# A change to a kernel

A Trainium2 kernel in raw Bass. Each change is traced through the code before it is run; then its result is given, and at the end why.

## The inputs

From the reference program:

~~~python
kernel_name = 'mk_xattn_ffn_d1_seqx_r4_4ab581'
~~~

The reference program's inputs, by name, type and shape:

~~~text
x: float32 [64, 128, 256]
ctx_1024: float32 [64, 128, 256]
L0_xattn_Wq: float32 [256, 256]
L0_xattn_bq: float32 [256]
L0_xattn_Wk: float32 [256, 256]
L0_xattn_bk: float32 [256]
L0_xattn_Wv: float32 [256, 256]
L0_xattn_bv: float32 [256]
L0_ffn_Wg: float32 [16, 256]
L0_ffn_W1: float32 [16, 256, 256]
L0_ffn_b1: float32 [16, 256]
L0_ffn_W2: float32 [16, 256, 256]
L0_ffn_b2: float32 [16, 256]
L0_ffn_W3: float32 [16, 256, 256]
L0_ffn_b3: float32 [16, 256]
~~~

## The kernel

This version passes the check below. Parts that the changes do not touch are left out, as marked.

~~~python
from contextlib import ExitStack
import concourse.bass as bass
from concourse import mybir
F32 = mybir.dt.float32
F16 = mybir.dt.float16
I32 = mybir.dt.int32
ALU = mybir.AluOpType
ACT = mybir.ActivationFunctionType
AX_X = mybir.AxisListType.X
P = 128
GB = 4
TB = 2
WS = 32.0
EPS = 1e-5
TOPK, NGRP, TOPG, ROUTE_SCALE = 4, 4, 2, 2.5
NOWHERE = 40000.0
SENTINEL = 9.0
STAGES = 4
def xattn_moe_kernel(nc, x, ctxT, wqkv, qk_bias, bv, wgT, wexpT, b13, b2, out):
    B, S, D = x.shape
    NE = b2.shape[0]
    DC = D // P
    T = B * S
    NB = T // P
    NG = NB // GB
    GT = GB * P
    EG = NE // NGRP
    W13 = 2 * D
    WE = DC * W13 + DC * D
    TR = TB * P
    NT = T * TOPK // TR + NE
    REG = T + TR
    ROW = 2 * D + 4 * NE
    W_AT, TO_AT = D, D + NE
    SCORE_SCALE = 1.0 / (float(D) ** 0.5)
    assert S == P and DC == 2 and NG % 2 == 0 and NG >= 2 * STAGES and NE == NG and NT % 2 == 0 and NE == 16
    x_rows = x.rearrange("(g b) s d -> g s b d", b=GB)
    rows_dram = nc.dram_tensor("expert_rows", [NE * REG + TR, ROW // 2], I32).ap()
    x2_dram = nc.dram_tensor("x2_rows", [T, D], F32).ap()
    y_dram = nc.dram_tensor("y_rows", [T * TOPK, D], F32).ap()
    x2_rows = x2_dram.rearrange("(g b s) d -> g s b d", b=GB, s=P)
    with ExitStack() as stack:
        def sb(name, shape, dt=F32):
            return stack.enter_context(nc.sbuf_tensor(name, shape, dt))
        def sem(name):
            return stack.enter_context(nc.semaphore(name))
        banks = [stack.enter_context(nc.psum_tensor(f"bank{i}", [P, 512], F32)) for i in range(8)]
# ... lines 48 to 52 left out
        ps_xt = banks[0:2]
# ... lines 54 to 57 left out
        before = sb("before", [P, P], F16)
        ones16 = sb("ones16", [P, P], F16)
        half = sb("half", [P, GB])
# ... lines 61 to 77 left out
        cin = sb("cin", [P, 2, DC, GT])
        xn = sb("xn", [P, GB, D])
        stat = sb("stat", [P, GB, 6])
        mv = sb("mv", [P, GB, 4])
        veps = sb("veps", [P, GB])
        rstd = sb("rstd", [P, GB])
        stat2 = sb("stat2", [P, GB, 6])
        mv2 = sb("mv2", [P, GB, 4])
        veps2 = sb("veps2", [P, GB])
        rstd2 = sb("rstd2", [P, GB])
        cT = sb("cT", [P, 2, DC, GT], F16)
        xT = sb("xT", [P, 2, DC, GT], F16)
        qT = sb("qT", [P, 2, DC, GT])
        kv = sb("kv", [P, 2, 2, DC * GT])
# ... lines 92 to 146 left out
        wt = sb("wt", [P, 2, TB, 2])
        y_to = sb("y_to", [P, 2, TB], I32)
        xt = cin[:, 1].rearrange("p c t -> p (c t)").bitcast(F16).rearrange("p (q h c t) -> p q h c t", q=2, h=2, c=DC)
# ... lines 150 to 154 left out
        CB = 2
        NC = NB // CB
# ... lines 157 to 161 left out
        small_in = sem("small_in")
        const_ok, setup_ok, w_ok = sem("const_ok"), sem("setup_ok"), sem("w_ok")
        b2_ok, b2_scaled = sem("b2_ok"), sem("b2_scaled")
        x_in, c_in, e_in = ([sem(f"{n}{k}") for k in range(2)] for n in ("x_in", "c_in", "e_in"))
        x2_out, rows_out = ([sem(f"{n}{k}") for k in range(2)] for n in ("x2_out", "rows_out"))
        stat_ok, mv_ok, veps_ok, rstd_ok = sem("stat_ok"), sem("mv_ok"), sem("veps_ok"), sem("rstd_ok")
        xn_ok = sem("xn_ok")
        c_hi, c_lo, x_turned, x_hi, x_lo = sem("c_hi"), sem("c_lo"), sem("x_turned"), sem("x_hi"), sem("x_lo")
        k_done, k_ok, v_done, v_ok, q_done, q_ok = sem("k_done"), sem("k_ok"), sem("v_done"), sem("v_ok"), sem("q_done"), sem("q_ok")
        e_hi, e_lo = sem("e_hi"), sem("e_lo")
        score_done, smax_ok, nmax_ok, prob_ok = sem("score_done"), sem("smax_ok"), sem("nmax_ok"), sem("prob_ok")
        rinv_ok, p_turned, p_ok, att_done, x2_ok = sem("rinv_ok"), sem("p_turned"), sem("p_ok"), sem("att_done"), sem("x2_ok")
        stat2_ok, mv2_ok, veps2_ok, rstd2_ok = sem("stat2_ok"), sem("mv2_ok"), sem("veps2_ok"), sem("rstd2_ok")
        x2n_ok, row_hi, row_lo = sem("x2n_ok"), sem("row_hi"), sem("row_lo")
# ... lines 176 to 179 left out
        wt_ok = sem("wt_ok")
        t_turned, xt_ok, h_done, silu_ok, hid_ok = sem("t_turned"), sem("xt_ok"), sem("h_done"), sem("silu_ok"), sem("hid_ok")
        h_hi, h_lo, y_done, ysum_ok, yw_ok, to_ok = sem("h_hi"), sem("h_lo"), sem("y_done"), sem("ysum_ok"), sem("yw_ok"), sem("to_ok")
# ... lines 183 to 187 left out
        SEL_AT, READ_AT, ROUTE_OPS = 18, 30, 33
        def wait(eng, s, value):
            if isinstance(value, int) and value <= 0:
                return
            eng.wait_ge(s, value)
        def arrived(eng, sems, g, par, per=16):
            eng.wait_ge(sems[par], per * (g // 2 + 1) if isinstance(g, int) else (per // 2) * (g - par) + per)
        def settled(eng, sems, g, par, per=16):
            if isinstance(g, int):
                wait(eng, sems[par], per * (g // 2))
            else:
                eng.wait_ge(sems[par], (per // 2) * (g - par))
        def pipeline(eng, step):
            def run(t, odd):
                def at(s, f):
                    if not isinstance(t, int) or 0 <= t - s < NG:
                        f(t - s, (odd + s) % 2)
                step(at)
            for t in range(STAGES):
                run(t, t % 2)
            with eng.Fori(STAGES // 2, NG // 2) as i:
                run(2 * i, 0)
                run(2 * i + 1, 1)
            for t in range(NG, NG + STAGES - 1):
                run(t, t % 2)
        def tiles(eng, first, body, last=None):
            for j in range(first):
                body(j, j % 2)
            with eng.Fori(first // 2, NT // 2) as i:
                body(2 * i, 0)
                body(2 * i + 1, 1)
        block = stack.enter_context(nc.Block())
        @block.sync
        def _(sp):
# ... lines 222 to 227 left out
            def load(g, par):
                wait(sp, c_lo, DC * (g - 1))
                sp.dma_start(cin[:, par], ctxT[g]).then_inc(c_in[par], 16)
                wait(sp, x2_ok, GB * (g - 1))
                sp.dma_start(xin[:, par], x_rows[g]).then_inc(x_in[par], 16)
                wait(sp, e_lo, g - 1)
                sp.dma_start(stage[:, par], wexpT[g]).then_inc(e_in[par], 16)
                if isinstance(g, int) and g == 1:
                    sp.wait_ge(setup_ok, 1)
                    for b in range(TB):
                        sp.dma_start(rows_dram[NE * REG + b * P:NE * REG + (b + 1) * P, :], pad_row[:, :].bitcast(I32)).then_inc(spare_in, 16)
            def store(g, par):
                sp.wait_ge(x2_ok, GB * (g + 1))
                sp.dma_start(x2_rows[g], x2[:, par]).then_inc(x2_out[par], 16)
            def step(at):
                at(0, load)
                at(1, store)
# ... lines 245 to 256 left out
            def load_tile(j, par):
                row = sp.value_load(tile_row[0:1, bass.ds(j, 1)], min_val=0, max_val=NE * REG)
                wait(sp, t_turned, j - 1)
                wait(sp, wt_ok, j - 1)
                sp.dma_start(rows_i[:, par, 0:TB], rows_dram[bass.ds(row, TR), :].rearrange("(b p) w -> p b w", p=P)).then_inc(t_in[par], 16)
            tiles(sp, 2, load_tile)
            def load_sum(n, par):
                if isinstance(n, int) and n == 0:
                    for k in range(2):
                        sp.wait_ge(y_out[k], 16 * TB * NT // 2)
                wait(sp, part_ok, n - 1)
                sp.dma_start(y4[par].rearrange("p b k d -> p b (k d)"), y_dram[bass.ds(n * (CB * P * TOPK), CB * P * TOPK), :]
                             .rearrange("(b p k) d -> p b (k d)", b=CB, k=TOPK)).then_inc(y_in[par], 16)
                wait(sp, res_ok, n - 1)
                sp.dma_start(x2r[:, par], x2_dram[bass.ds(n * (CB * P), CB * P), :].rearrange("(b p) d -> p b d", p=P)).then_inc(x2_in[par], 16)
# ... lines 272 to 277 left out
        def _(pool):
            n = [0]
            def const(ins):
                n[0] += 1
                ins.then_inc(const_ok, 1)
# ... lines 283 to 302 left out
            const(pool.tensor_scalar(first_row[:, :], first_row[:, :], float(REG), 1.0, ALU.mult, ALU.add))
            pool.wait_ge(const_ok, n[0])
            pool.tensor_copy(ident16[:, :], ident[:, :]).then_inc(setup_ok, 1)
            def carry(k):
                wait(pool, carried, k)
                pool.tensor_tensor(pool_carrier[:, :], half[:, 0:1], half[:, 1:2], ALU.add).then_inc(carried, 1)
            def power(g, par):
                pool.wait_ge(veps_ok, g + 1)
                pool.tensor_tensor(rstd[:, :], veps[:, :], half[:, :], ALU.pow).then_inc(rstd_ok, 1)
            def power2(g, par):
                pool.wait_ge(veps2_ok, g + 1)
                pool.tensor_tensor(rstd2[:, :], veps2[:, :], half[:, :], ALU.pow).then_inc(rstd2_ok, 1)
            def scatter(g, par):
                pool.wait_ge(route, ROUTE_OPS * (g + 1))
                pool.wait_ge(row_lo, g + 1)
                carry(g)
                for b in range(GB):
                    for k in range(TOPK):
                        pool.indirect_dma_start(rows_dram, bass.IndirectOffsetOnAxis(ap=row_at[:, par, b, k:k + 1], axis=0),
                                                rows_i[:, par, b], None).then_inc(rows_out[par], 16)
            def step(at):
                at(0, power)
                at(2, power2)
                at(3, scatter)
            pipeline(pool, step)
            pool.wait_ge(pad_ok, 1)
            for e in range(NE):
                for b in range(TB):
                    pool.indirect_dma_start(rows_dram, bass.IndirectOffsetOnAxis(ap=pad_idx[:, e, b:b + 1], axis=0),
                                            pad_row[:, :].bitcast(I32), None).then_inc(pad_in, 16)
            def send(j, par):
                pool.wait_ge(to_ok, j + 1)
                pool.wait_ge(yw_ok, TB * (j + 1))
                carry(j + NG)
                for b in range(TB):
                    pool.indirect_dma_start(y_dram, bass.IndirectOffsetOnAxis(ap=y_to[:, par, b:b + 1], axis=0),
                                            yw[:, par, b], None, bounds_check=T * TOPK - 1, oob_is_err=False).then_inc(y_out[par], 16)
            tiles(pool, 0, send)
            for par in range(2):
                pool.wait_ge(y_out[par], 16 * TB * NT // 2)
        @block.scalar
        def _(act):
            act.wait_ge(small_in, 16 * 5)
            act.mul(whi[:, :, :, :], wraw, WS).then_inc(w_ok, 1)
            act.mul(wg_hi[:, :, :], wg_raw[:, :, :], WS).then_inc(w_ok, 1)
            def split_c(g, par):
                arrived(act, c_in, g, par)
                for c in range(DC):
                    wait(act, v_done, 2 * g)
                    act.copy(cT[:, 0, c], cin[:, par, c]).then_inc(c_hi, 1)
            def split_e(g, par):
                arrived(act, e_in, g, par)
                act.mul(wexp[:, bass.ds(g, 1), 0, :].rearrange("p a w -> p (a w)"), stage[:, par], WS).then_inc(e_hi, 1)
            def split_x(g, par):
                for c in range(DC):
                    act.wait_ge(x_turned, DC * g + c + 1)
                    wait(act, q_done, DC * g)
                    act.copy(xT[:, 0, c], ps_turn[c][:, :]).then_inc(x_hi, 1)
            def projections(g, par):
                for c in range(DC):
                    act.wait_ge(k_done, DC * g + c + 1)
                    wait(act, score_done, g - 1)
                    act.activation(kT[:, par, c], ps_proj[c][:, :], ACT.Identity, bias=qkb[:, 1, c:c + 1], scale=1.0 / WS).then_inc(k_ok, 1)
                for c in range(DC):
                    act.wait_ge(q_done, DC * g + c + 1)
                    act.activation(qT[:, par, c], ps_proj[c][:, :], ACT.Identity, bias=qkb[:, 0, c:c + 1], scale=1.0 / WS).then_inc(q_ok, 1)
            def exponentials(g, par):
                act.wait_ge(nmax_ok, g + 1)
                wait(act, p_turned, g)
                wait(act, rinv_ok, g)
                for b in range(GB):
                    act.activation(prob[:, b], ps_score[:, b * P:(b + 1) * P], ACT.Exp, bias=nmax[:, b:b + 1],
                                   scale=SCORE_SCALE, accum_out=psums[:, b:b + 1]).then_inc(prob_ok, 1)
            def copy_p(g, par):
                act.wait_ge(p_turned, g + 1)
                wait(act, att_done, 2 * g)
                act.copy(pT[:, :, :], ps_prob[:, :].rearrange("p (b q) -> p b q", b=GB)).then_inc(p_ok, 1)
            def row_halves(g, par):
                act.wait_ge(x2n_ok, g + 1)
                settled(act, rows_out, g, par, 16 * GB * TOPK)
                act.copy(rows[:, par, :, 0:D], x2n[:, :, :]).then_inc(row_hi, 1)
            def copy_x2T(g, par):
                for h in range(2):
                    act.wait_ge(x2_turned, 2 * g + h + 1)
                    wait(act, gate_done, g)
                    act.copy(x2T[:, :, :, h * 2 * P:(h + 1) * 2 * P],
                             ps_turn[h][:, :].bitcast(F16).rearrange("p (h c t) -> p h c t", h=2, c=DC)).then_inc(x2T_ok, 1)
            def gate(g, par):
                act.wait_ge(gate_done, g + 1)
                wait(act, route, ROUTE_OPS * (g - 1) + SEL_AT)
                act.activation(gexp[:, :, :], ps_prob[:, 0:GB * NE].rearrange("p (b e) -> p b e", b=GB), ACT.Exp,
                               scale=-1.0 / WS).then_inc(gexp_ok, 1)
            def step(at):
                at(0, split_c)
                at(1, exponentials)
                at(2, row_halves)
                at(0, split_x)
                at(1, copy_p)
                at(2, copy_x2T)
                at(2, gate)
                at(0, split_e)
                at(0, projections)
# ... lines 405 to 407 left out
            act.wait_ge(table_ok, 1)
            def hidden(j, par):
                e = act.value_load(tile_exp[0:1, bass.ds(j, 1)], min_val=0, max_val=NE - 1)
                act.wait_ge(h_done, j + 1)
                wait(act, hid_ok, DC * (j - 1))
                for c in range(DC):
                    act.activation(silu[:, par, c], ps_h1[par][:, c * TR:(c + 1) * TR], ACT.Silu,
                                   bias=b13s[:, 0, c, bass.ds(e, 1)], scale=1.0 / WS).then_inc(silu_ok, 1)
                act.wait_ge(hid_ok, DC * (j + 1))
                wait(act, y_done, j - 1)
                act.copy(hT[:, par, 0], hid[:, par]).then_inc(h_hi, 1)
            def weigh(j, par):
                act.wait_ge(ysum_ok, j + 1)
                settled(act, y_out, j, par, 16 * TB)
                for b in range(TB):
                    act.mul(yw[:, par, b], ysum[:, par, b], wt[:, par, b, 0:1]).then_inc(yw_ok, 1)
# ... lines 424 to 432 left out
            def store(n, par):
                act.wait_ge(res_ok, n + 1)
                act.dma_start(out.rearrange("b s d -> (b s) d")[bass.ds(n * (CB * P), CB * P), :].rearrange("(b p) d -> p b d", p=P),
                              res[:, par]).then_inc(res_out[par], 16)
# ... lines 437 to 442 left out
        def _(dve):
# ... lines 444 to 449 left out
            dve.wait_ge(w_ok, 3)
            dve.tensor_scalar(b13s[:, 1], b13s[:, 1], WS, None, ALU.mult).then_inc(w_ok, 1)
            for lo_, raw_, hi_ in ((wlo, wraw, whi),):
                dve.scalar_tensor_tensor(out=lo_[:, :, :, :].rearrange("p n c f -> p (n c f)"),
                                         in0=raw_.rearrange("p n c f -> p (n c f)"), scalar=WS,
                                         in1=hi_[:, :, :, :].rearrange("p n c f -> p (n c f)"),
                                         op0=ALU.mult, op1=ALU.subtract).then_inc(w_ok, 1)
            dve.scalar_tensor_tensor(out=wg_lo[:, :, :].rearrange("p c e -> p (c e)"), in0=wg_raw[:, :, :].rearrange("p c e -> p (c e)"),
                                     scalar=WS, in1=wg_hi[:, :, :].rearrange("p c e -> p (c e)"),
                                     op0=ALU.mult, op1=ALU.subtract).then_inc(w_ok, 1)
            dve.wait_ge(setup_ok, 1)
            dve.tensor_copy(next_row[:, :], first_row[:, :]).then_inc(w_ok, 1)
            def moments(st, m, veps_, m_ok, v_ok, g):
                dve.tensor_tensor(m[:, :, 1], st[:, :, 1], st[:, :, 4], ALU.subtract).then_inc(m_ok, 1)
                dve.scalar_tensor_tensor(out=m[:, :, 2], in0=st[:, :, 2], scalar=EPS * D, in1=st[:, :, 5],
                                         op0=ALU.add, op1=ALU.add).then_inc(m_ok, 1)
                dve.wait_ge(m_ok, 4 * g + 2)
                dve.scalar_tensor_tensor(out=m[:, :, 0], in0=m[:, :, 1], scalar=0.5, in1=st[:, :, 4],
                                         op0=ALU.mult, op1=ALU.add).then_inc(m_ok, 1)
                dve.scalar_tensor_tensor(out=m[:, :, 3], in0=m[:, :, 1], scalar=0.25, in1=m[:, :, 1],
                                         op0=ALU.mult, op1=ALU.mult).then_inc(m_ok, 1)
                dve.wait_ge(m_ok, 4 * g + 4)
                dve.scalar_tensor_tensor(out=veps_[:, :], in0=m[:, :, 2], scalar=1.0 / D, in1=m[:, :, 3],
                                         op0=ALU.mult, op1=ALU.add).then_inc(v_ok, 1)
            def stats(g, par):
                arrived(dve, x_in, g, par)
                for b in range(GB):
                    dve.bn_stats(stat[:, b], xin[:, par, b]).then_inc(stat_ok, 1)
                dve.wait_ge(stat_ok, GB * (g + 1))
                moments(stat, mv, veps, mv_ok, veps_ok, g)
            def split_c(g, par):
                for c in range(DC):
                    dve.wait_ge(c_hi, DC * g + c + 1)
                    dve.tensor_tensor(cT[:, 1, c], cin[:, par, c], cT[:, 0, c], ALU.subtract).then_inc(c_lo, 1)
            def norm(g, par):
                dve.wait_ge(rstd_ok, g + 1)
                wait(dve, x_turned, DC * g)
                for b in range(GB):
                    last = dve.tensor_scalar(xn[:, b], xin[:, par, b], mv[:, b, 0:1], rstd[:, b:b + 1],
                                             ALU.subtract, ALU.mult)
                last.then_inc(xn_ok, 1)
            def split_x(g, par):
                for c in range(DC):
                    dve.wait_ge(x_hi, DC * g + c + 1)
                    dve.tensor_tensor(xT[:, 1, c], ps_turn[c][:, :], xT[:, 0, c], ALU.subtract).then_inc(x_lo, 1)
            def split_e(g, par):
                dve.wait_ge(e_hi, g + 1)
                dve.scalar_tensor_tensor(out=wexp[:, bass.ds(g, 1), 1, :].rearrange("p a w -> p (a w)"), in0=stage[:, par], scalar=WS,
                                         in1=wexp[:, bass.ds(g, 1), 0, :].rearrange("p a w -> p (a w)"),
                                         op0=ALU.mult, op1=ALU.subtract).then_inc(e_lo, 1)
            def values(g, par):
                for c in range(2):
                    dve.wait_ge(v_done, 2 * g + c + 1)
                    wait(dve, att_done, 2 * (g - 1))
                    dve.scalar_tensor_tensor(out=vv[:, par, 2 * c:2 * c + 2], in0=ps_proj[c][:, :].rearrange("p (b f) -> p b f", b=2),
                                             scalar=1.0 / WS, in1=bv_all[:, :].rearrange("p (a f) -> p a f", a=1).broadcast_to([P, 2, D]),
                                             op0=ALU.mult, op1=ALU.add).then_inc(v_ok, 1)
            def maxima(g, par):
                dve.wait_ge(score_done, g + 1)
                dve.tensor_reduce(smax[:, :], ps_score[:, :].rearrange("p (b k) -> p b k", b=GB), AX_X, ALU.max).then_inc(smax_ok, 1)
                dve.wait_ge(smax_ok, g + 1)
                wait(dve, prob_ok, GB * g)
                dve.tensor_scalar(nmax[:, :], smax[:, :], -SCORE_SCALE, None, ALU.mult).then_inc(nmax_ok, 1)
            def residual(g, par):
                dve.wait_ge(prob_ok, GB * (g + 1))
                dve.reciprocal(rinv[:, :], psums[:, :]).then_inc(rinv_ok, 1)
                dve.wait_ge(rinv_ok, g + 1)
                settled(dve, x2_out, g, par)
                for b in range(GB):
                    dve.wait_ge(att_done, 2 * g + b // 2 + 1)
                    dve.scalar_tensor_tensor(out=x2[:, par, b], in0=ps_att[b // 2][:, (b % 2) * D:(b % 2 + 1) * D],
                                             scalar=rinv[:, b:b + 1], in1=xin[:, par, b],
                                             op0=ALU.mult, op1=ALU.add).then_inc(x2_ok, 1)
            def stats2(g, par):
                dve.wait_ge(x2_ok, GB * (g + 1))
                for b in range(GB):
                    dve.bn_stats(stat2[:, b], x2[:, par, b]).then_inc(stat2_ok, 1)
                dve.wait_ge(stat2_ok, GB * (g + 1))
                moments(stat2, mv2, veps2, mv2_ok, veps2_ok, g)
            def norm2(g, par):
                dve.wait_ge(rstd2_ok, g + 1)
                wait(dve, row_hi, g)
                for b in range(GB):
                    last = dve.tensor_scalar(x2n[:, b], x2[:, par, b], mv2[:, b, 0:1], rstd2[:, b:b + 1],
                                             ALU.subtract, ALU.mult)
                last.then_inc(x2n_ok, 1)
            def row_halves(g, par):
                dve.wait_ge(row_hi, g + 1)
                dve.tensor_tensor(rows[:, par, :, D:2 * D], x2n[:, :, :], rows[:, par, :, 0:D], ALU.subtract).then_inc(row_lo, 1)
            n = [0]
            def seq(ins):
                n[0] += 1
                return ins.then_inc(route, 1)
            def settle(g):
                dve.wait_ge(route, ROUTE_OPS * g + n[0])
            def over(ap, k):
                return ap
# ... lines 547 to 570 left out
                def spread(t):
                    return t[:, :, :].rearrange("p b (g a) -> p b g a", a=1).broadcast_to([P, GB, NGRP, EG])
# ... lines 573 to 609 left out
            def place(g, par):
# ... lines 611 to 622 left out
                settle(g)
                settled(dve, rows_out, g, par, 16 * GB * TOPK)
                seq(dve.tensor_scalar(row_at[:, par], top_key[:, :, 0:TOPK], -1.0, None, ALU.add))
                assert n[0] == ROUTE_OPS, n[0]
            def step(at):
                at(0, stats)
                at(1, maxima)
                at(0, split_c)
                at(2, stats2)
                at(0, norm)
                at(2, norm2)
                at(2, row_halves)
                at(0, split_x)
                at(1, residual)
                at(3, choose)
                at(0, values)
                at(0, split_e)
                at(3, place)
            pipeline(dve, step)
            n[0] = 0
            def tab(ins):
                n[0] += 1
                ins.then_inc(table, 1)
                dve.wait_ge(table, n[0])
            dve.wait_ge(route, ROUTE_OPS * NG)
            dve.tensor_tensor(pad_idx[:, :, :], pad_at[:, :, :], next_row[:, :].rearrange("p (e a) -> p e a", a=1)
                              .broadcast_to([P, NE, TB]), ALU.add).then_inc(pad_ok, 1)
            tab(dve.tensor_tensor(cnt[:, :], next_row[0:1, :], first_row[0:1, :], ALU.subtract))
            tab(dve.tensor_scalar(cnt_i[:, :], cnt[:, :], float(TR - 1), None, ALU.add))
# ... lines 652 to 665 left out
            tab(dve.scalar_tensor_tensor(out=tile_b, in0=tile_r, scalar=float(TR), in1=tile_s, op0=ALU.mult, op1=ALU.add))
            tab(dve.tensor_scalar(tile_row, tile_b, float(NE * REG), None, ALU.min))
            dve.tensor_scalar(tile_exp, tile_e, float(NE - 1), None, ALU.min).then_inc(table_ok, 1)
            dve.wait_ge(table_ok, 1)
            dve.wait_ge(b2_scaled, 1)
            def copy_xt(j, par):
                e = dve.value_load(tile_exp[0:1, bass.ds(j, 1)], min_val=0, max_val=NE - 1)
                arrived(dve, t_in, j, par)
                wait(dve, yw_ok, TB * (j - 1))
                wait(dve, to_ok, j - 1)
                dve.tensor_copy(wt[:, par], tin_f[:, par, :, W_AT:W_AT + 2 * NE].rearrange("p b (s e) -> p b s e", e=NE)
                                [:, :, :, bass.ds(e, 1)].rearrange("p b s a -> p b (s a)")).then_inc(wt_ok, 1)
                dve.wait_ge(t_turned, j + 1)
                wait(dve, h_done, j - 1)
                dve.tensor_copy(xt[:, par], ps_xt[par][:, :].bitcast(F16).rearrange("p (h c t) -> p h c t", h=2, c=DC)).then_inc(xt_ok, 1)
            def hidden(j, par):
                e = dve.value_load(tile_exp[0:1, bass.ds(j, 1)], min_val=0, max_val=NE - 1)
                for c in range(DC):
                    dve.wait_ge(silu_ok, DC * j + c + 1)
                    if c == 0:
                        wait(dve, h_hi, j - 1)
                    dve.scalar_tensor_tensor(out=hid[:, par, c], in0=ps_h3[par][:, c * TR:(c + 1) * TR],
                                             scalar=b13s[:, 1, c, bass.ds(e, 1)], in1=silu[:, par, c],
                                             op0=ALU.add, op1=ALU.mult).then_inc(hid_ok, 1)
            def low(j, par):
                dve.wait_ge(h_hi, j + 1)
                dve.tensor_tensor(hT[:, par, 1], hid[:, par], hT[:, par, 0], ALU.subtract).then_inc(h_lo, 1)
            def results(j, par):
                e = dve.value_load(tile_exp[0:1, bass.ds(j, 1)], min_val=0, max_val=NE - 1)
                dve.wait_ge(y_done, j + 1)
                wait(dve, yw_ok, TB * (j - 1))
                dve.tensor_tensor(ysum[:, par], ps_y[par][:, :].rearrange("p (b d) -> p b d", b=TB),
                                  b2all[:, bass.ds(e, 1), :].broadcast_to([P, TB, D]), ALU.add).then_inc(ysum_ok, 1)
                settled(dve, y_out, j, par, 16 * TB)
                dve.tensor_copy(y_to[:, par], wt[:, par, :, 1]).then_inc(to_ok, 1)
            copy_xt(0, 0)
            copy_xt(1, 1)
            hidden(0, 0)
            low(0, 0)
            hidden(1, 1)
            low(1, 1)
            results(0, 0)
            with dve.Fori(1, NT // 2) as i:
                for k in range(2):
                    copy_xt(2 * i + k, k)
                    hidden(2 * i + k, k)
                    low(2 * i + k, k)
                    results(2 * i + k - 1, 1 - k)
            results(NT - 1, 1)
            def last_sum(n, par):
                arrived(dve, y_in, n, par)
                wait(dve, part1_ok, n)
                dve.tensor_tensor(part, y4[par][:, :, 0:2], y4[par][:, :, 2:4], ALU.add).then_inc(part_ok, 1)
                dve.wait_ge(part_ok, n + 1)
                wait(dve, res_ok, n)
                dve.tensor_tensor(part1, part[:, :, 0, :], part[:, :, 1, :], ALU.add).then_inc(part1_ok, 1)
                dve.wait_ge(part1_ok, n + 1)
                arrived(dve, x2_in, n, par)
                settled(dve, res_out, n, par)
                dve.tensor_tensor(res[:, par], part1, x2r[:, par], ALU.add).then_inc(res_ok, 1)
            for n_ in range(2):
                last_sum(n_, n_)
# ... lines 728 to 731 left out
        def _(pe):
            pe.wait_ge(setup_ok, 1)
            pe.wait_ge(w_ok, 7)
            PASSES = ((0, 0), (0, 1), (1, 0))
            W = (whi, wlo)
            G = (wg_hi, wg_lo)
            def product(out_ap, pairs):
                for k, (lhs, rhs) in enumerate(pairs):
                    last = pe.matmul(out_ap, lhs, rhs, start=(k == 0), stop=(k == len(pairs) - 1))
                return last
            def scores(g, par):
                pe.wait_ge(q_ok, DC * (g + 1))
                pe.wait_ge(k_ok, DC * (g + 1))
                wait(pe, prob_ok, GB * g)
                wait(pe, route, ROUTE_OPS * (g - 3) + READ_AT)
                for b in range(GB):
                    t = slice(b * P, (b + 1) * P)
                    last = product(ps_score[:, t], [(qT[:, par, c, t], kT[:, par, c, t]) for c in range(DC)])
                last.then_inc(score_done, 1)
            def turn_p(g, par):
                pe.wait_ge(prob_ok, GB * (g + 1))
                wait(pe, p_ok, g)
                wait(pe, gexp_ok, g - 1)
                for b in range(GB):
                    last = pe.transpose(ps_prob[:, b * P:(b + 1) * P], prob[:, b], ident[:, :])
                last.then_inc(p_turned, 1)
            def attend(g, par):
                pe.wait_ge(p_ok, g + 1)
                pe.wait_ge(v_ok, 2 * (g + 1))
                wait(pe, x2_ok, GB * g)
                for b in range(GB):
                    last = product(ps_att[b // 2][:, (b % 2) * D:(b % 2 + 1) * D], [(pT[:, b], vv[:, par, b])])
                    if b % 2:
                        last.then_inc(att_done, 1)
            def turn_x2(g, par):
                pe.wait_ge(row_hi, g + 1)
                pe.wait_ge(row_lo, g + 1)
                for h in range(2):
                    wait(pe, x_lo, DC * (g + 2) + h + 1 if not isinstance(g, int) else min(DC * (g + 2) + h + 1, DC * NG))
                    v = ps_turn[h][:, :].bitcast(F16).rearrange("p (h c t) -> p h c t", h=2, c=DC)
                    for b in range(2):
                        for a in range(2):
                            for c in range(DC):
                                last = pe.transpose(v[:, a, c, b * P:(b + 1) * P],
                                                    rows[:, par, 2 * h + b, a * D + c * P:a * D + (c + 1) * P], ident16[:, :])
                    last.then_inc(x2_turned, 1)
            def gate(g, par):
                pe.wait_ge(x2T_ok, 2 * (g + 1))
                wait(pe, p_ok, g + 2 if not isinstance(g, int) else min(g + 2, NG))
                for b in range(GB):
                    last = product(ps_prob[:, b * NE:(b + 1) * NE],
                                   [(x2T[:, a, c, b * P:(b + 1) * P], G[w][:, c]) for c in range(DC) for a, w in PASSES])
                last.then_inc(gate_done, 1)
            def turn_x(g, par):
                pe.wait_ge(xn_ok, g + 1)
                for c in range(DC):
                    wait(pe, x2T_ok, 2 * (g - 3) + c + 1)
                    wait(pe, x_lo, DC * (g - 1) + c + 1)
                    for b in range(GB):
                        last = pe.transpose(ps_turn[c][:, b * P:(b + 1) * P], xn[:, b, c * P:(c + 1) * P], ident[:, :])
                    last.then_inc(x_turned, 1)
            def project_kv(g, par):
                for f in range(DC):
                    pe.wait_ge(c_lo, DC * (g + 1))
                    wait(pe, q_ok, DC * (g - 1) + f + 1)
                    product(ps_proj[f][:, :], [(W[w][:, 1, c, f * P:(f + 1) * P], cT[:, a, c])
                                               for c in range(DC) for a, w in PASSES]).then_inc(k_done, 1)
                for h in range(2):
                    pe.wait_ge(k_ok, DC * g + h + 1)
                    for b in (2 * h, 2 * h + 1):
                        last = product(ps_proj[h][:, (b % 2) * D:(b % 2 + 1) * D],
                                       [(cT[:, a, c, b * P:(b + 1) * P], W[w][:, 2, c]) for c in range(DC) for a, w in PASSES])
                    last.then_inc(v_done, 1)
            def project_q(g, par):
                pe.wait_ge(x_lo, DC * (g + 1))
                for f in range(DC):
                    pe.wait_ge(v_ok, 2 * g + f + 1)
                    product(ps_proj[f][:, :], [(W[w][:, 0, c, f * P:(f + 1) * P], xT[:, a, c])
                                               for c in range(DC) for a, w in PASSES]).then_inc(q_done, 1)
            def ranks(g, par):
                pe.wait_ge(route, ROUTE_OPS * g + SEL_AT)
                wait(pe, prob_ok, GB * (g + 3) if not isinstance(g, int) else GB * min(g + 3, NG))
                pe.matmul(ps_rank, before[:, :], sel[:, :, 0:NE], start=True, stop=False, skip_group_check=True)
                for b in range(GB - 1):
                    pe.matmul(ps_rank[:, (b + 1) * NE:], ones16[:, :], sel[:, b:b + 1, 0:NE].broadcast_to([P, GB - 1 - b, NE]),
                              start=False, stop=(b == GB - 2), skip_group_check=True)
                for b in range(GB):
                    last = pe.matmul(ps_total, ones16[:, :], sel[:, b, 0:NE], start=(b == 0), stop=(b == GB - 1), skip_group_check=True)
                last.then_inc(rank_done, 1)
            def step(at):
                at(1, scores)
                at(0, turn_x)
                at(1, turn_p)
                at(2, turn_x2)
                at(1, attend)
                at(2, gate)
                at(0, project_kv)
                at(3, ranks)
                at(0, project_q)
            pipeline(pe, step)
            pe.wait_ge(table_ok, 1)
            def turn_tile(j, par):
                arrived(pe, t_in, j, par)
                wait(pe, xt_ok, j - 1)
                v = ps_xt[par][:, :].bitcast(F16).rearrange("p (h c t) -> p h c t", h=2, c=DC)
                for a in range(2):
                    for c in range(DC):
                        for b in range(TB):
                            last = pe.transpose(v[:, a, c, b * P:(b + 1) * P], tin[:, par, b, a * D + c * P:a * D + (c + 1) * P], ident16[:, :])
                last.then_inc(t_turned, 1)
            def up(j, par):
                e = pe.value_load(tile_exp[0:1, bass.ds(j, 1)], min_val=0, max_val=NE - 1)
                pe.wait_ge(xt_ok, j + 1)
                wait(pe, hid_ok, DC * (j - 1))
                for m, bank in enumerate((ps_h1[par], ps_h3[par])):
                    for i in range(DC):
                        at = m * D + i * P
                        last = product(bank[:, i * TR:(i + 1) * TR],
                                       [(wexp[:, bass.ds(e, 1), w, c * W13 + at:c * W13 + at + P].rearrange("p a f -> p (a f)"), xt[:, par, a, c])
                                        for c in range(DC) for a, w in PASSES])
                last.then_inc(h_done, 1)
            def down(j, par):
                e = pe.value_load(tile_exp[0:1, bass.ds(j, 1)], min_val=0, max_val=NE - 1)
                pe.wait_ge(h_hi, j + 1)
                pe.wait_ge(h_lo, j + 1)
                wait(pe, ysum_ok, j - 1)
                for b in range(TB):
                    last = product(ps_y[par][:, b * D:(b + 1) * D],
                                   [(hT[:, par, a, c, b * P:(b + 1) * P],
                                     wexp[:, bass.ds(e, 1), w, DC * W13 + c * D:DC * W13 + (c + 1) * D].rearrange("p a f -> p (a f)"))
                                    for c in range(DC) for a, w in PASSES])
                last.then_inc(y_done, 1)
            turn_tile(0, 0)
            turn_tile(1, 1)
            up(0, 0)
            up(1, 1)
            down(0, 0)
            turn_tile(2, 0)
            with pe.Fori(1, NT // 2 - 1) as i:
                for k in range(2):
                    turn_tile(2 * i + k + 1, 1 - k)
                    up(2 * i + k, k)
                    down(2 * i + k - 1, 1 - k)
            turn_tile(NT - 1, 1)
            up(NT - 2, 0)
            down(NT - 3, 1)
            up(NT - 1, 1)
            down(NT - 2, 0)
            down(NT - 1, 1)
_OUTS = [((64, 128, 256), 'float32')]
def kernel(**inputs):
    import numpy as _np
    import concourse.bacc as _bacc
    from concourse import mybir as _mybir
    from concourse.bass_utils import run_bass_kernel_spmd as _run
    a = {k: _np.asarray(v) for k, v in inputs.items()}
    E, D = a['L0_ffn_Wg'].shape
    C = D // P
    def chunks(w):
        w = w.reshape(*w.shape[:-2], C, P, w.shape[-1])
        return _np.swapaxes(w, -3, -2).reshape(*w.shape[:-3], P, C * w.shape[-1])
    flip = lambda w: _np.swapaxes(w, -1, -2)
    up = _np.concatenate([flip(a['L0_ffn_W1']), flip(a['L0_ffn_W3'])], axis=-1)
    laid = {
        'x': a['x'],
        'ctxT': a['ctx_1024'].reshape(-1, GB * P, C, P).transpose(0, 3, 2, 1),
        'wqkv': _np.stack([chunks(a[f'L0_xattn_W{n}']).reshape(P, C, D) for n in 'qkv'], axis=1),
        'qk_bias': _np.stack([a['L0_xattn_bq'].reshape(C, P).T, a['L0_xattn_bk'].reshape(C, P).T], axis=1),
        'bv': a['L0_xattn_bv'],
        'wgT': chunks(a['L0_ffn_Wg'].T).reshape(P, C, E),
        'wexpT': _np.concatenate([chunks(up), chunks(flip(a['L0_ffn_W2']))], axis=-1),
        'b13': _np.stack([a[f'L0_ffn_b{n}'].reshape(E, C, P).transpose(2, 1, 0) for n in '13'], axis=1),
        'b2': a['L0_ffn_b2'],
    }
    nc = _bacc.Bacc("TRN2", target_bir_lowering=False, num_devices=1)
    arrays, args = {}, []
    for name, v in laid.items():
        v = _np.ascontiguousarray(v)
        arrays[f"in_{name}_dram"] = v
        args.append(nc.dram_tensor(f"in_{name}_dram", v.shape, _mybir.dt.from_np(v.dtype), kind="ExternalInput").ap())
    for i, (shape, dtype) in enumerate(_OUTS):
        dt = _mybir.dt.from_np(_np.dtype(dtype))
        args.append(nc.dram_tensor(f"out_{i}_dram", shape, dt, kind="ExternalOutput").ap())
    xattn_moe_kernel(nc, *args)
    r = _run(nc, [arrays], core_ids=[0])
    got = tuple(r.results[0][f"out_{i}_dram"] for i in range(len(_OUTS)))
    return got[0]
~~~

## The check

Each version is built for the chip and then run in the instruction-level simulator with its race detector on. The run must end, and the outputs must be finite and agree with the reference within bounds. A version can fail by a data race, a semaphore race, a deadlock, NaN or inf, wrong values, a read of memory that it has not written, or a refusal by the build. The simulator fills memory that was never written with NaN and refuses most reads of bytes that still belong to an earlier tile. The race detector takes semaphore waits and drains, with what follows from them, as order. Queue order serves between TensorE's matmuls and transposes, except in the row-tile case below; on another engine it does not order a compute instruction's write after an earlier compute instruction's read, whatever the distance. It also counts as data races, when nothing orders them, two engines on one PSUM bank and 32-partition quadrant, reads included; two matmuls from different row tiles of one tiling mode into one bank and quadrant; and two Pool instructions in which different Q7 cores both read or both write the same 16 partitions, the cores being counted from each operand's start partition. A wait on an engine's compute instruction covers its earlier compute instructions. Most reads of SBUF or PSUM bytes last written under another tensor's name are refused, padding included.

## Change 1, to the kernel above

~~~diff
--- before.py
+++ after.py
@@ -81,6 +81,8 @@
         mv = sb("mv", [P, GB, 4])
         veps = sb("veps", [P, GB])
         rstd = sb("rstd", [P, GB])
+        lnv, rstd0, newton = sb("lnv", [P, GB]), sb("rstd0", [P, GB]), sb("newton", [P, 2, GB])
+        lnv2, rstd02, newton2 = sb("lnv2", [P, GB]), sb("rstd02", [P, GB]), sb("newton2", [P, 2, GB])
         stat2 = sb("stat2", [P, GB, 6])
         mv2 = sb("mv2", [P, GB, 4])
         veps2 = sb("veps2", [P, GB])
@@ -165,6 +167,8 @@
         x_in, c_in, e_in = ([sem(f"{n}{k}") for k in range(2)] for n in ("x_in", "c_in", "e_in"))
         x2_out, rows_out = ([sem(f"{n}{k}") for k in range(2)] for n in ("x2_out", "rows_out"))
         stat_ok, mv_ok, veps_ok, rstd_ok = sem("stat_ok"), sem("mv_ok"), sem("veps_ok"), sem("rstd_ok")
+        ln_ok, ln2_ok, rstd0_ok, rstd02_ok = sem("ln_ok"), sem("ln2_ok"), sem("rstd0_ok"), sem("rstd02_ok")
+        newton_ok, newton2_ok = sem("newton_ok"), sem("newton2_ok")
         xn_ok = sem("xn_ok")
         c_hi, c_lo, x_turned, x_hi, x_lo = sem("c_hi"), sem("c_lo"), sem("x_turned"), sem("x_hi"), sem("x_lo")
         k_done, k_ok, v_done, v_ok, q_done, q_ok = sem("k_done"), sem("k_ok"), sem("v_done"), sem("v_ok"), sem("q_done"), sem("q_ok")
@@ -306,12 +310,6 @@
             def carry(k):
                 wait(pool, carried, k)
                 pool.tensor_tensor(pool_carrier[:, :], half[:, 0:1], half[:, 1:2], ALU.add).then_inc(carried, 1)
-            def power(g, par):
-                pool.wait_ge(veps_ok, g + 1)
-                pool.tensor_tensor(rstd[:, :], veps[:, :], half[:, :], ALU.pow).then_inc(rstd_ok, 1)
-            def power2(g, par):
-                pool.wait_ge(veps2_ok, g + 1)
-                pool.tensor_tensor(rstd2[:, :], veps2[:, :], half[:, :], ALU.pow).then_inc(rstd2_ok, 1)
             def scatter(g, par):
                 pool.wait_ge(route, ROUTE_OPS * (g + 1))
                 pool.wait_ge(row_lo, g + 1)
@@ -321,8 +319,6 @@
                         pool.indirect_dma_start(rows_dram, bass.IndirectOffsetOnAxis(ap=row_at[:, par, b, k:k + 1], axis=0),
                                                 rows_i[:, par, b], None).then_inc(rows_out[par], 16)
             def step(at):
-                at(0, power)
-                at(2, power2)
                 at(3, scatter)
             pipeline(pool, step)
             pool.wait_ge(pad_ok, 1)
@@ -345,6 +341,16 @@
             act.wait_ge(small_in, 16 * 5)
             act.mul(whi[:, :, :, :], wraw, WS).then_inc(w_ok, 1)
             act.mul(wg_hi[:, :, :], wg_raw[:, :, :], WS).then_inc(w_ok, 1)
+            def power(g, par):
+                act.wait_ge(veps_ok, g + 1)
+                act.activation(lnv[:, :], veps[:, :], ACT.Ln).then_inc(ln_ok, 1)
+                act.wait_ge(ln_ok, g + 1)
+                act.activation(rstd0[:, :], lnv[:, :], ACT.Exp, scale=-0.5).then_inc(rstd0_ok, 1)
+            def power2(g, par):
+                act.wait_ge(veps2_ok, g + 1)
+                act.activation(lnv2[:, :], veps2[:, :], ACT.Ln).then_inc(ln2_ok, 1)
+                act.wait_ge(ln2_ok, g + 1)
+                act.activation(rstd02[:, :], lnv2[:, :], ACT.Exp, scale=-0.5).then_inc(rstd02_ok, 1)
             def split_c(g, par):
                 arrived(act, c_in, g, par)
                 for c in range(DC):
@@ -393,7 +399,9 @@
                 act.activation(gexp[:, :, :], ps_prob[:, 0:GB * NE].rearrange("p (b e) -> p b e", b=GB), ACT.Exp,
                                scale=-1.0 / WS).then_inc(gexp_ok, 1)
             def step(at):
+                at(0, power)
                 at(0, split_c)
+                at(2, power2)
                 at(1, exponentials)
                 at(2, row_halves)
                 at(0, split_x)
@@ -471,6 +479,13 @@
                 dve.wait_ge(m_ok, 4 * g + 4)
                 dve.scalar_tensor_tensor(out=veps_[:, :], in0=m[:, :, 2], scalar=1.0 / D, in1=m[:, :, 3],
                                          op0=ALU.mult, op1=ALU.add).then_inc(v_ok, 1)
+            def refine(y0, y0_ok, v, nw, nw_ok, y, y_ok, g):
+                dve.wait_ge(y0_ok, g + 1)
+                dve.scalar_tensor_tensor(out=nw[:, 0], in0=y0[:, :], scalar=-0.5, in1=y0[:, :], op0=ALU.mult, op1=ALU.mult).then_inc(nw_ok, 1)
+                dve.wait_ge(nw_ok, 2 * g + 1)
+                dve.tensor_tensor(nw[:, 1], nw[:, 0], v[:, :], ALU.mult).then_inc(nw_ok, 1)
+                dve.wait_ge(nw_ok, 2 * g + 2)
+                dve.scalar_tensor_tensor(out=y[:, :], in0=nw[:, 1], scalar=1.5, in1=y0[:, :], op0=ALU.add, op1=ALU.mult).then_inc(y_ok, 1)
             def stats(g, par):
                 arrived(dve, x_in, g, par)
                 for b in range(GB):
@@ -482,6 +497,7 @@
                     dve.wait_ge(c_hi, DC * g + c + 1)
                     dve.tensor_tensor(cT[:, 1, c], cin[:, par, c], cT[:, 0, c], ALU.subtract).then_inc(c_lo, 1)
             def norm(g, par):
+                refine(rstd0, rstd0_ok, veps, newton, newton_ok, rstd, rstd_ok, g)
                 dve.wait_ge(rstd_ok, g + 1)
                 wait(dve, x_turned, DC * g)
                 for b in range(GB):
@@ -527,6 +543,7 @@
                 dve.wait_ge(stat2_ok, GB * (g + 1))
                 moments(stat2, mv2, veps2, mv2_ok, veps2_ok, g)
             def norm2(g, par):
+                refine(rstd02, rstd02_ok, veps2, newton2, newton2_ok, rstd2, rstd2_ok, g)
                 dve.wait_ge(rstd2_ok, g + 1)
                 wait(dve, row_hi, g)
                 for b in range(GB):
@@ -626,10 +643,10 @@
                 assert n[0] == ROUTE_OPS, n[0]
             def step(at):
                 at(0, stats)
+                at(2, stats2)
                 at(1, maxima)
+                at(0, norm)
                 at(0, split_c)
-                at(2, stats2)
-                at(0, norm)
                 at(2, norm2)
                 at(2, row_halves)
                 at(0, split_x)
@@ -669,15 +686,16 @@
             dve.wait_ge(table_ok, 1)
             dve.wait_ge(b2_scaled, 1)
             def copy_xt(j, par):
+                dve.wait_ge(t_turned, j + 1)
+                wait(dve, h_done, j - 1)
+                dve.tensor_copy(xt[:, par], ps_xt[par][:, :].bitcast(F16).rearrange("p (h c t) -> p h c t", h=2, c=DC)).then_inc(xt_ok, 1)
+            def copy_wt(j, par):
                 e = dve.value_load(tile_exp[0:1, bass.ds(j, 1)], min_val=0, max_val=NE - 1)
                 arrived(dve, t_in, j, par)
                 wait(dve, yw_ok, TB * (j - 1))
                 wait(dve, to_ok, j - 1)
                 dve.tensor_copy(wt[:, par], tin_f[:, par, :, W_AT:W_AT + 2 * NE].rearrange("p b (s e) -> p b s e", e=NE)
                                 [:, :, :, bass.ds(e, 1)].rearrange("p b s a -> p b (s a)")).then_inc(wt_ok, 1)
-                dve.wait_ge(t_turned, j + 1)
-                wait(dve, h_done, j - 1)
-                dve.tensor_copy(xt[:, par], ps_xt[par][:, :].bitcast(F16).rearrange("p (h c t) -> p h c t", h=2, c=DC)).then_inc(xt_ok, 1)
             def hidden(j, par):
                 e = dve.value_load(tile_exp[0:1, bass.ds(j, 1)], min_val=0, max_val=NE - 1)
                 for c in range(DC):
@@ -698,19 +716,22 @@
                                   b2all[:, bass.ds(e, 1), :].broadcast_to([P, TB, D]), ALU.add).then_inc(ysum_ok, 1)
                 settled(dve, y_out, j, par, 16 * TB)
                 dve.tensor_copy(y_to[:, par], wt[:, par, :, 1]).then_inc(to_ok, 1)
+            def tile_step(j, par, more):
+                if more:
+                    copy_xt(j + 1, 1 - par)
+                hidden(j, par)
+                low(j, par)
+                copy_wt(j, par)
+                if not isinstance(j, int) or j:
+                    results(j - 1, 1 - par)
             copy_xt(0, 0)
-            copy_xt(1, 1)
-            hidden(0, 0)
-            low(0, 0)
-            hidden(1, 1)
-            low(1, 1)
-            results(0, 0)
-            with dve.Fori(1, NT // 2) as i:
-                for k in range(2):
-                    copy_xt(2 * i + k, k)
-                    hidden(2 * i + k, k)
-                    low(2 * i + k, k)
-                    results(2 * i + k - 1, 1 - k)
+            tile_step(0, 0, True)
+            tile_step(1, 1, True)
+            with dve.Fori(1, NT // 2 - 1) as i:
+                tile_step(2 * i, 0, True)
+                tile_step(2 * i + 1, 1, True)
+            tile_step(NT - 2, 0, True)
+            tile_step(NT - 1, 1, False)
             results(NT - 1, 1)
             def last_sum(n, par):
                 arrived(dve, y_in, n, par)
@@ -861,22 +882,20 @@
                                      wexp[:, bass.ds(e, 1), w, DC * W13 + c * D:DC * W13 + (c + 1) * D].rearrange("p a f -> p (a f)"))
                                     for c in range(DC) for a, w in PASSES])
                 last.then_inc(y_done, 1)
+            def tile_step(j, par, more):
+                if more:
+                    turn_tile(j + 1, 1 - par)
+                up(j, par)
+                if not isinstance(j, int) or j:
+                    down(j - 1, 1 - par)
             turn_tile(0, 0)
-            turn_tile(1, 1)
-            up(0, 0)
-            up(1, 1)
-            down(0, 0)
-            turn_tile(2, 0)
+            tile_step(0, 0, True)
+            tile_step(1, 1, True)
             with pe.Fori(1, NT // 2 - 1) as i:
-                for k in range(2):
-                    turn_tile(2 * i + k + 1, 1 - k)
-                    up(2 * i + k, k)
-                    down(2 * i + k - 1, 1 - k)
-            turn_tile(NT - 1, 1)
-            up(NT - 2, 0)
-            down(NT - 3, 1)
-            up(NT - 1, 1)
-            down(NT - 2, 0)
+                tile_step(2 * i, 0, True)
+                tile_step(2 * i + 1, 1, True)
+            tile_step(NT - 2, 0, True)
+            tile_step(NT - 1, 1, False)
             down(NT - 1, 1)
 _OUTS = [((64, 128, 256), 'float32')]
 def kernel(**inputs):
~~~

### Trace

1. Hunks in diff order.
   - New SBUF tiles lnv, rstd0, newton and their "2" twins, [P,4] or [P,2,4] F32.
   - Six semaphores: ln_ok, ln2_ok, rstd0_ok, rstd02_ok, newton_ok, newton2_ok.
   - Pool loses power and power2.
   - ACT gains power (Ln, then Exp with scale -0.5) at stage 0 and power2 at stage 2.
   - DVE gains refine inside norm and norm2. Its step order moves stats2 and norm earlier and split_c later.
   - The tile phase splits copy_xt into copy_xt and copy_wt, with copy_wt(j) after low(j). DVE and PE get a common tile_step shape.

2. Arithmetic and operands. refine forms -0.5·y0·y0, multiplies by v, then (that + 1.5)·y0, which is the Newton step for v^-0.5. veps is a variance plus EPS, so Ln has a positive argument. ACT and DVE may both use SBUF F32. `gate` already calls activation with no bias. Each new tile is written under its own name before its first read: lnv by Ln, rstd0 by Exp, newton[:,0] and newton[:,1] by refine. The tiles add about 128 bytes per partition; the total cannot be formed from the printed lines.

3. Can power(g+1) overwrite lnv or rstd0 too early? Take g=4. ACT power(5) waits veps_ok ≥ 6, made by stats(5). DVE reaches stats(5) after norm(4), where refine waited `y0_ok, g + 1` = 5 and norm then waited rstd_ok ≥ 5. Exp(4) has read lnv, and all three refine ops have read rstd0. At g=0 there is no earlier reader, and g=15 is like g=4. The twins run the same way through stats2 and norm2.

4. newton and veps counts. newton_ok rises by 2 per group: at g=0 the waits are 1 and 2, at g=15 they are 31 and 32. Only DVE increments it. nw[:,0] of g+1 is written after nw_ok ≥ 2g+2, and nw[:,1] after rstd_ok ≥ g+1. moments(g+1) writes veps after rstd0_ok ≥ g+1 (Ln has read it) and nw_ok ≥ 2g+2 (DVE has read it).

5. WAR on mv, rstd, mv2 and rstd2, which norm and norm2 read on DVE. Between norm(g) and stats(g+1) stands split_x(g), waiting x_hi; that comes from ACT after x_turned, and PE turned after xn_ok ≥ g+1. For norm2(g), row_halves(g) waits row_hi ≥ g+1, which follows x2n_ok. Both stand before the next writes in the new order.

6. Does the new order make a cycle in the first phase? At trip t, ACT runs power(t), split_c(t), power2(t-2), exponentials(t-1). DVE runs stats(t), stats2(t-2), maxima(t-1), norm(t), split_c(t). power needs the first DVE entry, power2 the second, exponentials the third. norm needs power(t), and split_c needs c_hi from ACT's second entry. PE scores(t-1) needs q_ok and k_ok from trip t-1. No ring appears. Pool's scatter keeps its own route and row_lo waits, so nothing hung on the removed Pool waits. The bodies of choose and place are partly left out; their waits are untouched.

7. Tile phase, progress. NT = 8192·4/256 + 16 = 144. PE issues turn 0, turn 1, up 0, turn 2, up 1, down 0, and so on. turn_tile(2) needs xt_ok ≥ 1, from copy_xt(0). up(1) needs xt_ok ≥ 2, from copy_xt(1), which DVE issues before hidden(0). down(0) needs h_lo ≥ 1, from low(0). load_tile(j) waits wt_ok ≥ j-1, i.e. copy_wt(j-2), issued in tile_step(j-2), before tile j is wanted. The Fori covers tiles 2 to 141, and 142 and 143 follow. Counts match and no cycle is found in the printed lines; the ACT loop around hidden and weigh is left out.

8. Buffers xt and wt against reuse. copy_xt(j) waits h_done ≥ j-1, so up(j-2) has finished with xt[par]. copy_wt(j) waits yw_ok ≥ 2(j-1) and to_ok ≥ j-1, so weigh(j-2) and the y_to copy of results(j-2) are finished with wt[par]. weigh(j) reads wt after ysum_ok ≥ j+1, made by a later DVE instruction than copy_wt(j); a wait on it covers copy_wt(j).

9. Who orders copy_wt(j)'s write before DVE's own read in results(j), `dve.tensor_copy(y_to[:, par], wt[:, par, :, 1])`? Nothing there waits on wt_ok. The Trainium skill's Vector engine page states that DVE's pipeline drain does not make a same-engine read-after-write safe and that a semaphore is the fence. It also measured one intervening op as removing staleness, but the check takes semaphore waits and drains as order. So a wait has to reach back.
   - Middle trip, j=4: copy_wt(4) sits in tile_step(4) and results(4) in tile_step(5). Between them, low(5) waits h_hi ≥ 6, and ACT produced that after hid_ok ≥ 12, i.e. DVE's hidden(5), later than copy_wt(4). Ordered.
   - First, j=0: results(0) is in tile_step(1), after low(1). Ordered the same way.

10. Last trip, j=143, par 1. DVE issues copy_xt(143) in tile_step(142), then hidden(143), low(143), copy_wt(143), results(142), results(143). No hidden or low comes after copy_wt(143). The waits left are:
   - results(142): y_done ≥ 143 and yw_ok ≥ 2·141 reach weigh(140) and down(142), all fed by DVE work before copy_wt(143). settled on y_out[0] = 32·71 needs sends of even tiles to 140.
   - results(143): y_done ≥ 144. down(143) waited h_hi ≥ 144 and h_lo ≥ 144 (low(143), before copy_wt) and ysum_ok ≥ 142 (results(141), in tile_step(142)).
   - yw_ok ≥ 2·142 = 284: weigh(141), after ysum_ok ≥ 142. Also before copy_wt(143).
   - settled on y_out[1] = 32·71: odd tiles to 141, after to_ok ≥ 142. Before copy_wt(143).
   
   wt_ok's only waiter is SP, whose last value is wt_ok ≥ 142, meaning copy_wt(141). None covers copy_wt(143). value_load only fetches the expert number and is no printed wait on this write. The y_to copy therefore reads wt[:, 1, :, 1] against an unordered write.

11. In the version before, wt was copied in copy_xt(143), ahead of hidden(143) and low(143), and low's h_hi wait covered it. Moving the copy behind low removes that cover only where no next tile follows. Other RAW pairs on DVE, such as part_ok in last_sum, have explicit waits.

12. Weighing. The Ln/Exp/Newton path closes on counts. The tail pair copy_wt(143) and the y_to copy in results(143) is unordered on every schedule, so a data race on SBUF tile wt is forecast. The remaining doubt is whether the detector counts a same-engine read-after-write with three DVE operations between.

Verdict before the run: it fails with a data race (chance of passing: 14 in 100).

### Result

The version failed with a data race.

~~~text
RaceCondition: Single-core race (core 0)
READ(wt) without proper synchronization with prior op WRITE(wt) which is DVE instruction #2456, but this READ is only synchronized with DVE instructions through #2455.
Prior Instruction I-2913 : DVE TensorCopy out=[dt.float32@wt_set+4:[[8, 128], [1, 4]]] in=[dt.float32@rows_set:R[DVE_tmp_2918][[2304, 128], [288, 2], [16, 2]]]  update:S[wt_ok]++1
Current Instruction I-2959 : DVE TensorCopy wait:S[y_out1]>=2272 out=[dt.int32@y_to_set+2:[[4, 128], [1, 2]]] in=[dt.float32@wt_set+5:[[8, 128], [2, 2]]]  update:S[to_ok]++1
~~~

## Trying a fix

Step 10 found it: DVE #2456, I-2913, is copy_wt(143), and I-2959, waiting y_out1 ≥ 2272, is the y_to copy in results(143), synchronized only through #2455. A wait on wt_ok ≥ j + 1 before that copy orders every tile and keeps copy_wt after low.

~~~diff
--- before.py
+++ after.py
@@ -716,4 +716,5 @@
                                   b2all[:, bass.ds(e, 1), :].broadcast_to([P, TB, D]), ALU.add).then_inc(ysum_ok, 1)
                 settled(dve, y_out, j, par, 16 * TB)
+                dve.wait_ge(wt_ok, j + 1)
                 dve.tensor_copy(y_to[:, par], wt[:, par, :, 1]).then_inc(to_ok, 1)
             def tile_step(j, par, more):
~~~

Each copy_wt(j) raises wt_ok once, before results(j) in DVE order, so j + 1 is reachable, 144 at the end. For earlier tiles copy_wt(j+1) may already have counted, but low(j+1)'s h_hi wait puts it after copy_wt(j), so no semaphore race should arise. No space is added. What remains is a second fault hidden behind this one, in the final sums or the values. Chance of passing: 88 in 100.

The patched version passed the check.

The run confirms that the added wait closes the reported race and that its count is reachable; the patched version was not run on a chip. The patch cures the fault and keeps `copy_wt` behind `low`. For tiles 0 to 142 the wait repeats order that already holds, so it gives up no part of the change. One `dve.wait_ge(wt_ok, NT)` before `results(NT - 1, 1)` would supply the missing order too.

## Why change 1 failed

The deciding rule is the check's: waits and drains make order, and DVE queue order does not order this read after write. In the earlier kernel the copy to `wt` stood in copy_xt, ahead of hidden and low, so low's h_hi wait covered it even for the last tile.

On a chip, harm is unlikely: the Trainium skill's Vector engine page measured one intervening DVE op as removing same-engine staleness, and three stand here. This pair was not run on hardware.

The trace in hindsight. Steps 9 to 11 decided it, and they hold: step 9 gave the cover of the earlier tiles, step 10 listed the waits left after copy_wt(143), and step 11 named the lost cover.

The result settles step 12's doubt: the detector does count the pair despite three operations between. The patched version passes, so the Ln/Exp/Newton counts and the progress argued in steps 2 to 8 hold in the simulator. Step 6 rested partly on the left-out bodies of choose and place, step 7 on the left-out ACT loop. Step 3 is wrong in one detail: only the first and third refine ops read `rstd0`, while the second reads `nw[:, 0]` and `v`. The order that it argues is unaffected, since the wait on rstd_ok covers all three.

To carry over. When a software-pipelined loop moves a write behind the instruction whose wait used to cover it, check the last iteration by itself: list the waits that remain after the write and see whether any reaches it before the same engine reads it back.
